# A change to a kernel

A Trainium2 kernel in raw Bass. Each change is traced through the code before it is run; then its result is given, and at the end why.

## The inputs

From the reference program:

~~~python
kernel_name = 'mk_flamingo_gated_d4_seqx_r8_b4f111'
~~~

The reference program's inputs, by name, type and shape:

~~~text
x: float32 [16, 128, 128]
ctx_1024: float32 [16, 128, 128]
mask_BxS2_bk0: bool [16, 128]
mask_Bx1xSxS2_ik1: int32 [16, 1, 128, 128]
mask_Bx1x1xS2_ik0: int32 [16, 1, 1, 128]
g_xattn: float32 [4]
g_ffn: float32 [4]
L0_xattn_ln_x_g: float32 [128]
L0_xattn_ln_x_b: float32 [128]
L0_xattn_ln_l_g: float32 [128]
L0_xattn_ln_l_b: float32 [128]
L0_xattn_q_gamma: float32 [64]
L0_xattn_k_gamma: float32 [64]
L0_xattn_W_q: float32 [128, 128]
L0_xattn_W_kv: float32 [128, 256]
L0_xattn_W_out: float32 [128, 128]
L0_xattn_b_out: float32 [128]
L0_ffn_gate_weight: float32 [16, 128]
L0_ffn_expert_up: float32 [16, 128, 64]
L0_ffn_expert_down: float32 [16, 64, 128]
L0_ffn_shared_up: float32 [128, 256]
L0_ffn_shared_down: float32 [256, 128]
L1_xattn_Wq: float32 [128, 1024]
L1_xattn_Wk: float32 [128, 1024]
L1_xattn_Wv: float32 [128, 1024]
L1_xattn_Wo: float32 [1024, 128]
L1_xattn_bo: float32 [128]
L1_ffn_W_fc: float32 [512, 128]
L1_ffn_b_fc: float32 [512]
L1_ffn_A_fc: float32 [16, 128]
L1_ffn_B_fc: float32 [512, 16]
L1_ffn_W_proj: float32 [128, 512]
L1_ffn_b_proj: float32 [128]
L1_ffn_A_proj: float32 [16, 512]
L1_ffn_B_proj: float32 [128, 16]
L2_xattn_Wq: float32 [128, 128]
L2_xattn_bq: float32 [128]
L2_xattn_Wk: float32 [128, 128]
L2_xattn_bk: float32 [128]
L2_xattn_Wv: float32 [128, 128]
L2_xattn_bv: float32 [128]
L2_xattn_Wo: float32 [128, 128]
L2_xattn_bo: float32 [128]
L2_ffn_gate_w: float32 [8, 128]
L2_ffn_expert_w: float32 [8, 128, 128]
L2_ffn_expert_b: float32 [8, 128]
L2_ffn_combine_w: float32 [128, 128]
L3_xattn_wq: float32 [128, 128]
L3_xattn_bq: float32 [128]
L3_xattn_wk: float32 [128, 128]
L3_xattn_bk: float32 [128]
L3_xattn_wv: float32 [128, 128]
L3_xattn_bv: float32 [128]
L3_xattn_wo: float32 [128, 128]
L3_xattn_bo: float32 [128]
L3_ffn_gate_weight: float32 [32, 128]
L3_ffn_e_score_correction_bias: float32 [32]
L3_ffn_experts_gate_up: float32 [32, 128, 128]
L3_ffn_experts_down: float32 [32, 128, 64]
L3_ffn_shared_gate_w: float32 [128, 128]
L3_ffn_shared_up_w: float32 [128, 128]
L3_ffn_shared_down_w: float32 [128, 128]
~~~

## The kernel

This version passes the check below. Parts that the changes do not touch are left out, as marked.

~~~python
import concourse.bass as bass
from concourse import mybir
from contextlib import ExitStack
F32 = mybir.dt.float32
BF16 = mybir.dt.bfloat16
I32 = mybir.dt.int32
U8 = mybir.dt.uint8
ALU = mybir.AluOpType
ACT = mybir.ActivationFunctionType
AX = mybir.AxisListType
P = 128
NB = 16
T = NB * P
GB = 4
NG = NB // GB
GT = GB * P
LN_EPS = 1e-5
# ... lines 18 to 50 left out
class Kernel:
    def __init__(self, nc, ctx, dram, out):
        self.nc, self.ctx, self.dram, self.out = nc, ctx, dram, out
        self.psum = ctx.enter_context(nc.psum_tensor("psum", [P, 8, 512], F32))
        self.bank = [self.psum[:, i, :] for i in range(8)]
        sb = self.sb
        self.x = sb("x", [P, T])
        self.xnt = sb("xnt", [P, T])
        self.ctx_tok = sb("ctx_tok", [P, T])
        self.ctxt = sb("ctxt", [P, T])
        self.big = [sb(f"big{i}", [P, T]) for i in range(3)]
        self.negb = sb("negb", [P, T])
        self.mask16 = self.negb[:, 0:T // 2].bitcast(BF16)
        self.ident = sb("ident", [P, P])
        self.headmask8 = sb("headmask8", [P, 16])
        self.headmask64 = sb("headmask64", [P, 2])
        self.headmask4 = sb("headmask4", [P, 4])
        self.ones8 = sb("ones8", [P, 4, 32])
        self.ident16 = sb("ident16", [P, P], BF16)
        self.gated_bo = sb("gated_bo", [P, 4, P])
        self.pick = sb("pick", [96, NB, P], BF16)
        self.mask3i = sb("mask3i", [96, P], I32)
        self.mask3f = sb("mask3f", [96, 2, P])
        self.mask3p = sb("mask3p", [96, 2, P], BF16)
        self.cols = sb("cols", [P, NCOL])
        self.rows = sb("rows", [P, NROW])
        self.gate = sb("gate", [P, 8])
        self.gbias = sb("gbias", [P, 8])
        self.minus_half = sb("minus_half", [P, NB])
        self.mv = sb("mv", [P, NB * 2])
        self.bn = sb("bn", [P, 2 * 6])
        self.x_new = sb("x_new", [P, 2, P])
        self.mv_new = sb("mv_new", [P, 2, 2])
        self.rstd = sb("rstd", [P, 5 * NB])
        self.mask0 = sb("mask0", [P, T], U8)
        self.mask2 = sb("mask2", [P, T], I32)
        self.w = {}
        self.sels = sb("sels", [P, 2048], BF16)
        self.combt = sb("combt", [P, T], BF16)
        self.own, self.cleared = [], []
        self.work = sb("work", [P, 13 * 1024])
        self.xn = self.work[:, 0:T]
        self.tail_bias = {0: "b_out0"}
    def sb(self, name, shape, dt=F32):
        return self.ctx.enter_context(self.nc.sbuf_tensor(name, shape, dt))
    def sem(self, name):
        one = self.nc.alloc_semaphore(name)
        self.own.append(one)
        return one
    def stage(self, make, *args, **named):
        self.own = []
        make(self, *args, **named)
        for one in self.own:
            self.nc.gpsimd.sem_clear(one)
        for one in self.cleared:
            self.nc.release_semaphore(one)
        self.cleared = self.own
# ... lines 108 to 130 left out
    def __init__(self, k):
        self.k, self.at = k, 0
    def take(self, words, pattern=None, **sizes):
        a = self.k.work[:, self.at:self.at + words]
        self.at += words
        assert self.at <= 13 * 1024, self.at
        return a.rearrange(pattern, **sizes) if pattern else a
# ... lines 138 to 246 left out
def normalise(k, tag, src, dst, dst_t=None, gain=None, bias=None, stats=False, twice=False, loads=()):
    nc = k.nc
    chain, rooted = k.sem(f"{tag}_chain"), k.sem(f"{tag}_std")
    normed, turned, copied = k.sem(f"{tag}_normed"), k.sem(f"{tag}_turned"), k.sem(f"{tag}_copied")
    mv = k.mv[:, :].rearrange("p (b two) -> p b two", two=2)
    var, std, r, t, r2 = (k.rstd[:, n * NB:(n + 1) * NB] for n in range(5))
    with nc.Block() as block:
# ... lines 254 to 256 left out
        def _(dve):
            done = [0]
            def link(ins):
                done[0] += 1
                ins.then_inc(chain, 1)
                dve.wait_ge(chain, done[0])
            if stats:
                bn = k.work[:, 12 * 1024:12 * 1024 + 6 * NB].rearrange("p (b c) -> p b c", b=NB)
                for b in range(NB):
                    ins = dve.bn_stats(bn[:, b, :], src[:, b * P:(b + 1) * P])
                link(ins)
                for b in range(NB):
                    ins = dve.bn_aggr(mv[:, b, :], bn[:, b, :])
# ... lines 270 to 293 left out
        def _(act):
# ... lines 295 to 299 left out
            if dst_t is not None:
                for g in range(NG):
                    act.wait_ge(turned, g + 1)
                    act.activation(dst_t[:, g * GT:(g + 1) * GT], k.bank[g][:, :], ACT.Identity,
                                   scale=gain if gain is not None else 1.0,
                                   bias=bias if bias is not None else 0.0).then_inc(copied, 1)
# ... lines 306 to 314 left out
def residual(k, dve, sub, b, psum, added, stated, slot, n):
    xb = k.x[:, bass.ds(b * P, P)]
# ... lines 317 to 328 left out
def l0_queries_keys_values(k, lat_t, ctxn_t, qn, kl, kc, v):
    nc, bank = k.nc, k.bank
    a = Arena(k)
    sq = a.take(2 * 3 * P, "p (n c) -> p n c", n=2)
    total, root, inv = (a.take(12, "p (n h) -> p n h", n=2) for _ in range(3))
    normed = a.take(2 * 3 * P, "p (n c) -> p n c", n=2)
    S = {n: k.sem("l0p_" + n) for n in
         ("proj", "sq", "total", "root", "guard", "inv", "scaled", "turn", "copied", "sel")}
# ... lines 337 to 339 left out
    with nc.Block() as block:
# ... lines 341 to 369 left out
        def _(act):
            for n in range(NB + 2):
# ... lines 372 to 385 left out
                if n >= 2:
                    m = n - 2
                    act.wait_ge(S["turn"], m + 1)
                    for part, (dst, gamma) in enumerate(((qn, "q_gamma"), (kl, "k_gamma"),
                                                         (kc, "k_gamma"))):
                        ins = act.activation(dst[:, m * P:(m + 1) * P],
                                             bank[4 + m % 2][:, part * P:(part + 1) * P], ACT.Copy,
                                             scale=k.col(gamma))
# ... lines 394 to 422 left out
def l0_attention(k, qn, kl, kc, v):
    nc, bank, sub = k.nc, k.bank, 0
# ... lines 425 to 431 left out
    on = a.take(P)
    ot = a.take(P)
    yt = a.take(P)
    S = {n: k.sem("l0a_" + n) for n in
         ("qm", "score", "mask", "max", "exp", "turn", "pt", "pv", "inv", "on", "tail1", "ot",
          "proj", "yt", "tail2", "added", "stated")}
    per = 2
# ... lines 439 to 441 left out
    with nc.Block() as block:
# ... lines 443 to 480 left out
        def _(act):
            def step(i, j):
# ... lines 483 to 491 left out
                if at := back(i, j, 3, per, NB // per):
                    n, c = num(*at), at[1]
                    act.wait_ge(S["turn"], n + 1)
                    wait_count(act, S["pv"], n - 1)
                    act.activation(probt[:, c, :], bank[2 + c][:, :], ACT.Copy).then_inc(S["pt"], 1)
                if at := back(i, j, 0, per, NB // per):
                    n, c = num(*at), at[1]
                    wait_count(act, S["score"], n - 1)
                    for h in range(2):
                        act.activation(qm[:, c, h, :], qn[:, bass.ds(n * P, P)], ACT.Copy,
                                       scale=k.headmask64[:, h:h + 1]).then_inc(S["qm"], 1)
# ... lines 503 to 506 left out
        def _(dve):
            def step(i, j):
                if at := back(i, j, 1, per, NB // per):
# ... lines 510 to 512 left out
                    dve.tensor_tensor(s[:, :, 0:P], s[:, :, 0:P],
                                      k.negb[:, bass.ds(n * P, P)].unsqueeze(1).broadcast_to([P, 2, P]),
                                      ALU.add).then_inc(S["mask"], 1)
# ... lines 516 to 518 left out
                if at := back(i, j, 3, per, NB // per):
                    n, c = num(*at), at[1]
                    dve.wait_ge(S["exp"], (n + 1) * 2)
                    dve.reciprocal(rinv[:, c, :], rsum[:, c, :]).then_inc(S["inv"], 1)
                if at := back(i, j, 4, per, NB // per):
                    n, c = num(*at), at[1]
                    dve.wait_ge(S["inv"], n + 1)
                    dve.wait_ge(S["pv"], n + 1)
                    wait_count(dve, S["tail1"], n)
                    dve.tensor_tensor(on.rearrange("p (h c) -> p h c", h=2),
                                      bank[4][:, 0:P].rearrange("p (h c) -> p h c", h=2),
                                      rinv[:, c, :].unsqueeze(2).broadcast_to([P, 2, 64]), ALU.mult)\
                       .then_inc(S["on"], 1)
                tail.dve_add(dve, back(i, j, 7, per, NB // per))
            peeled(dve, NB // per, per, step, 8)
class Tail:
    def __init__(self, k, S, sub, num, on, ot, yt, wo, proj_bank):
        self.k, self.S, self.sub, self.num = k, S, sub, num
        self.on, self.ot, self.yt, self.wo = on, ot, yt, wo
        self.turned, self.proj, self.back = k.bank[5], k.bank[proj_bank], k.bank[7]
    def pe_turn(self, pe, at):
        if at:
            n, S = self.num(*at), self.S
            pe.wait_ge(S["on"], n + 1)
            wait_count(pe, S["ot"], n)
            if self.proj is self.turned:
                wait_count(pe, S["yt"], n)
            pe.transpose(self.turned[:, 0:P], self.on, self.k.ident[:, :]).then_inc(S["tail1"], 1)
    def act_turn(self, act, at):
        if at:
# ... lines 549 to 551 left out
            act.activation(self.ot, self.turned[:, 0:P], ACT.Copy).then_inc(S["ot"], 1)
    def pe_project(self, pe, at):
        if at:
            n, S = self.num(*at), self.S
            pe.wait_ge(S["ot"], n + 1)
# ... lines 557 to 559 left out
    def act_project(self, act, at):
        if at:
# ... lines 562 to 564 left out
            act.activation(self.yt, self.proj[:, 0:P], ACT.Identity, scale=k.gate[:, sub:sub + 1],
                           bias=k.gbias[:, sub:sub + 1]).then_inc(S["yt"], 1)
    def pe_back(self, pe, at):
        if at:
            n, S = self.num(*at), self.S
            pe.wait_ge(S["yt"], n + 1)
            wait_count(pe, S["added"], n)
            pe.transpose(self.back[:, 0:P], self.yt, self.k.ident[:, :]).then_inc(S["tail2"], 1)
    def dve_add(self, dve, at):
        if at:
# ... lines 575 to 580 stand in the diff
    qt = a.take(2 * GT, "p (n c) -> p n c", n=2)
    kt = a.take(2 * GT, "p (n c) -> p n c", n=2)
    vr = a.take(2 * GT, "p (n c) -> p n c", n=2)
# ... lines 584 to 589 left out
    ot = a.take(2 * P, "p (n c) -> p n c", n=2)
    bn = a.take(6)
    wq, wk, wv, wo = (k.w[n] for n in names)
# ... lines 593 to 599 stand in the diff
    def filled(b):
        return 3 + sum(fills(n) is not None for n in range(b))
# ... lines 602 to 604 left out
    with nc.Block() as block:
        @block.tensor
        def _(pe):
            pe.wait_ge(k.late[weights_of], k.late_count[weights_of])
            def project(g, which, out):
                s = slice(g * GT, (g + 1) * GT)
                if which == 0:
                    mm = pe.matmul(out[:, :], wk[:, :], k.ctxt[:, s], start=True, stop=True)
                elif which == 1:
                    mm = pe.matmul(out[:, :], wq[:, :], k.xnt[:, s], start=True, stop=True)
# ... lines 615 to 620 left out
            def score(b):
                c, q = b % 2, qt[:, (b // GB) % 2, (b % GB) * P:(b % GB + 1) * P]
                for half in range(2):
                    if b:
                        pe.wait_ge(S["sub"], 2 * b - 1 + half)
                    for g in (2 * half, 2 * half + 1):
                        lhs, rhs = mask_rows(b)
                        pe.matmul(bank[g][:, :].rearrange("p (i c) -> p i c", i=4), lhs,
                                  rhs.unsqueeze(1).broadcast_to([rhs.shape[0], 4, P]),
                                  start=True, stop=False)
                pe.wait_ge(S["q"], b // GB + 1)
                pe.wait_ge(S["km"], b + 1)
                for g in range(4):
                    r = slice(32 * g, 32 * g + 32)
                    mm = pe.matmul(bank[g][:, :], q[r, :], km[r, c, :, :].rearrange("p i c -> p (i c)"),
                                   start=False, stop=True)
                mm.then_inc(S["score"], 1)
            def turn(b, g):
                n = 4 * b + g
                if g % 2 == 0:
                    pe.wait_ge(S["exp"], 2 * b + g // 2 + 1)
                if n >= 2:
                    pe.wait_ge(S["pt"], n - 1)
                for i in range(4):
                    h = 4 * g + i
                    mm = pe.transpose(bank[4 + g % 2][:, i * P:(i + 1) * P],
                                      prob[:, b % 2, h * P:(h + 1) * P], k.ident[:, :])
                mm.then_inc(S["turn"], 1)
            def gather(b):
                pe.wait_ge(S["vp"], b + 1)
                if b:
                    pe.wait_ge(S["on"], b)
                for g in range(4):
                    pe.wait_ge(S["pt"], 4 * b + g + 1)
                    for i in range(4):
                        r, h = slice(32 * i, 32 * i + 32), 4 * g + i
# ... lines 657 to 664 left out
                mm.then_inc(S["pv"], 1)
            def out(b, fills_before):
                pe.wait_ge(S["on"], b + 1)
                if b:
                    pe.wait_ge(S["added"], b)
# ... lines 670 to 677 left out
            for b in range(NB + 1):
                if b < NB:
                    score(b)
                if b:
                    turn(b - 1, 0)
                    if at := fills(b):
                        if b >= 3:
                            pe.wait_ge(S["added"], b - 2)
                        elif b == 1:
                            pe.wait_ge(S["v"], 1)
                        if at[1] > 0:
                            pe.wait_ge(S["kq"[at[1] - 1]], at[0] + 1)
# ... lines 690 to 700 stand in the diff
            pool.memset(vp[:, :, :], 0.0).then_inc(S["zero"], 1)
            for b in range(NB + 1):
                if b < NB:
                    if b % GB == 0:
                        pool.wait_ge(S["k"], b // GB + 1)
                    if b >= 2:
                        pool.wait_ge(S["score"], b - 1)
                    kb = kt[:, (b // GB) % 2, (b % GB) * P:(b % GB + 1) * P]
                    pool.tensor_tensor(km[:, b % 2, :, :], kb.unsqueeze(1).broadcast_to([P, 4, P]),
                                       k.headmask4[:, :].unsqueeze(2).broadcast_to([P, 4, P]),
                                       ALU.mult).then_inc(S["km"], 1)
                if b:
                    m = b - 1
                    if m % GB == 0:
                        pool.wait_ge(S["v"], m // GB + 1)
                    if m == 0:
                        pool.wait_ge(S["zero"], 1)
                    if m >= 2:
                        pool.wait_ge(S["pv"], m - 1)
                    src = vr[:, (m // GB) % 2, (m % GB) * P:(m % GB + 1) * P]
                    pool.tensor_tensor(scatter(vp[:, m % 2, :]),
                                       src.rearrange("p (g i c) -> p g i c", g=4, i=4),
                                       bv.rearrange("p (g i c) -> p g i c", g=4, i=4),
# ... lines 724 to 732 stand in the diff
                if which == 0:
                    act.activation(kt[:, g % 2, :], src[:, :], ACT.Identity, bias=bias_k).then_inc(S["k"], 1)
                elif which == 1:
                    act.activation(qt[:, g % 2, :], src[:, :], ACT.Identity, scale=scale, bias=bias_q)\
                       .then_inc(S["q"], 1)
                else:
                    act.activation(vr[:, g % 2, :], src[:, :], ACT.Copy).then_inc(S["v"], 1)
            for n, src in enumerate((bank[4], bank[5], bank[7])):
# ... lines 741 to 746 stand in the diff
                    act.activation(p, p, ACT.Exp).then_inc(S["exp"], 1)
                for g in range(4):
                    act.wait_ge(S["turn"], 4 * b + g + 1)
                    act.activation(probt[:, g, :], bank[4 + g % 2][:, :], ACT.Copy).then_inc(S["pt"], 1)
# ... lines 751 to 761 stand in the diff
                dve.wait_ge(S["added"], b + 1)
                dve.bn_stats(bn, xb).then_inc(S["stated"], 1)
                dve.wait_ge(S["stated"], 2 * b + 1)
                dve.bn_aggr(k.mv[:, 2 * b:2 * b + 2], bn).then_inc(S["stated"], 1)
            def normalise_of(b):
                dve.wait_ge(S["pv"], b + 1)
                dve.reciprocal(rinv, bank[6][:, P:2 * P]).then_inc(S["inv"], 1)
                dve.wait_ge(S["inv"], b + 1)
# ... lines 770 to 776 stand in the diff
                    s = psum[:, 2 * half:2 * half + 2, :].rearrange("p n (i c) -> p (n i) c", i=4)
                    dve.tensor_reduce(nmax[:, b % 2, 8 * half:8 * half + 8], s, AX.X, ALU.max, negate=True)\
                       .then_inc(S["max"], 1)
                if b >= 2:
                    dve.wait_ge(S["turn"], 4 * (b - 1))
                for half in range(2):
                    s = psum[:, 2 * half:2 * half + 2, :].rearrange("p n (i c) -> p (n i) c", i=4)
                    dve.wait_ge(S["max"], 2 * b + half + 1)
                    dve.tensor_tensor(prob[:, b % 2, half * 1024:(half + 1) * 1024]
                                      .rearrange("p (h c) -> p h c", c=P), s,
                                      nmax[:, b % 2, 8 * half:8 * half + 8].unsqueeze(2)
                                      .broadcast_to([P, 8, P]), ALU.add).then_inc(S["sub"], 1)
# ... lines 789 to 795 left out
def wide_attention(k, tag, out_t, loads):
    nc, bank, psum, sub = k.nc, k.bank, k.psum, 2
# ... lines 798 to 806 left out
    bn = a.take(6)
    ot = k.big[2][:, :].rearrange("p (n c) -> p n c", n=2)
# ... lines 809 to 815 stand in the diff
    def q_src(u):
        return (k.xnt if u < NB else out_t)[:, tokens(u)]
    def k_src(u):
        return (k.ctxt if u < NB else out_t)[:, tokens(u)]
    def v_src(u):
        return (k.ctxt if u < NB else k.xnt)[:, tokens(u)]
    with nc.Block() as block:
        load_into_free(k, block, loads)
        @block.tensor
        def _(pe):
# ... lines 826 to 834 left out
            def score(u, half):
                if u:
                    pe.wait_ge(S["sub"], 2 * u - 1 + half)
                pe.wait_ge(S["kq"], 4 * u + 4)
# ... lines 839 to 844 left out
            def turn(u, half):
                pe.wait_ge(S["norm"], 2 * u + half + 1)
                for t in (2 * half, 2 * half + 1):
                    if t == 0:
                        pe.wait_ge(S["v"], 2 * u + 2)
                    elif t == 1 and u:
                        pe.wait_ge(S["ot"], 2 * u)
                    elif t > 1:
                        pe.wait_ge(S["pt"], 4 * u + t - 1)
                    for n in range(4):
                        c, r = 2 * t + n // 2, n % 2
                        mm = pe.transpose(bank[4 + t % 2][:, n * P:(n + 1) * P],
                                          prob[:, u % 2, 8 * half + 4 * r + c % 4, :], k.ident[:, :])
                    mm.then_inc(S["turn"], 1)
            def gather(u, half):
                out = bank[6 - half]
                pe.wait_ge(S["pt"], 4 * u + 2 * half + 2)
                if half == 0:
# ... lines 863 to 868 stand in the diff
                    t, n = 2 * half + c // 2, 2 * (c % 2)
                    for r in range(2):
# ... lines 871 to 874 left out
                mm.then_inc(S["pv"], 1)
            def project(u):
                pe.wait_ge(S["ot"], 2 * u + 2)
                if u + 1 == U:
                    pe.wait_ge(S["read"], u)
                for c in range(8):
                    one, other = wo[:, c * P:(c + 1) * P], ot[:, u % 2, c * P:(c + 1) * P]
                    if u >= NB:
                        one, other = other, one
                    mm = pe.matmul(bank[6][:, 0:P], one, other, start=(c == 0), stop=(c == 7))
# ... lines 885 to 887 left out
            for u in range(U + 2):
                ahead = u + 1 < U
                if u < U:
                    score(u, 0)
# ... lines 892 to 897 stand in the diff
                    fill(u + 1, 0, bank[7])
                if 1 <= u <= U:
                    turn(u - 1, 0)
                if ahead:
                    pe.wait_ge(S["kq"], 4 * u + 5)
                    fill(u + 1, 1, bank[7])
                if 1 <= u <= U:
                    turn(u - 1, 1)
                if ahead:
                    pe.wait_ge(S["kq"], 4 * u + 6)
                    fill(u + 1, 2, bank[7])
                if ahead:
                    if u:
                        pe.wait_ge(S["pt"], 4 * u - 1)
                    fill(u + 1, 3, bank[4])
                if 1 <= u <= U:
                    gather(u - 1, 0)
                    gather(u - 1, 1)
                if u < U:
                    if ahead:
                        pe.wait_ge(S["kq"], 4 * u + 7)
                    else:
                        pe.wait_ge(S["v"], 2 * u - 1)
                    fill_values(u, 0, bank[7])
                    if ahead:
                        pe.wait_ge(S["kq"], 4 * u + 8)
# ... lines 924 to 941 stand in the diff
                act.wait_ge(S["fill"], 4 * u + n + 1)
                at = slice((n % 2) * 512, (n % 2) * 512 + 512)
                if n < 2:
                    act.activation(kt[:, u % 2, at], src[:, :], ACT.Copy).then_inc(S["kq"], 1)
                else:
                    act.activation(qt[:, u % 2, at], src[:, :], ACT.Copy, scale=0.125).then_inc(S["kq"], 1)
# ... lines 948 to 951 left out
            def keep_turned(u, t):
                act.wait_ge(S["turn"], 4 * u + t + 1)
                act.activation(probt[:, t, :], bank[4 + t % 2][:, :], ACT.Copy).then_inc(S["pt"], 1)
            def keep_gathered(u, half):
                act.wait_ge(S["pv"], 2 * u + half + 1)
                act.activation(ot[:, u % 2, half * 512:(half + 1) * 512], bank[6 - half][:, :], ACT.Copy)\
                   .then_inc(S["ot"], 1)
            for n in range(4):
                evict(0, n, bank[4 + n])
            for u in range(U + 1):
# ... lines 962 to 969 stand in the diff
                if ahead:
                    evict(u + 1, 1, bank[7])
# ... lines 972 to 974 left out
                if ahead:
                    evict(u + 1, 2, bank[7])
                if u < U:
                    exponential(u, 1)
                if ahead:
                    evict(u + 1, 3, bank[4])
                if behind:
                    keep_gathered(u - 1, 0)
                    keep_gathered(u - 1, 1)
                if u < U:
                    for j, src in enumerate((bank[7], bank[4])):
# ... lines 986 to 991 stand in the diff
                dve.wait_ge(S["score"], 2 * u + half + 1)
                s = psum[:, 2 * half:2 * half + 2, :].rearrange("p n (i c) -> p (n i) c", i=4)
                h = slice(8 * half, 8 * half + 8)
                dve.tensor_reduce(nmax[:, u % 2, h], s, AX.X, ALU.max, negate=True).then_inc(S["max"], 1)
                if u >= 2:
                    dve.wait_ge(S["turn"], 4 * (u - 2) + 2 * half + 2)
                dve.wait_ge(S["max"], 2 * u + half + 1)
                dve.tensor_tensor(prob[:, u % 2, h, :], s,
                                  nmax[:, u % 2, h].unsqueeze(2).broadcast_to([P, 8, P]), ALU.add)\
                   .then_inc(S["sub"], 1)
            def total(u, half):
                h = slice(8 * half, 8 * half + 8)
                dve.wait_ge(S["exp"], 2 * u + half + 1)
                dve.tensor_reduce(rsum[:, u % 2, h], prob[:, u % 2, h, :], AX.X, ALU.add).then_inc(S["sum"], 1)
                dve.wait_ge(S["sum"], 2 * u + half + 1)
                dve.reciprocal(rinv[:, u % 2, h], rsum[:, u % 2, h]).then_inc(S["inv"], 1)
            def finish(u):
                b = u % NB
                dve.wait_ge(S["out"], u + 1)
                if u < NB:
                    dve.scalar_tensor_tensor(out=out_t[:, tokens(u)], in0=bank[6][:, 0:P], scalar=k.col("bo1"),
                                             in1=k.xnt[:, tokens(u)], op0=ALU.add, op1=ALU.add)\
# ... lines 1014 to 1026 stand in the diff
                    maximum(u, 1)
                if u >= 2:
                    finish(u - 2)
                if u < U:
# ... lines 1031 to 1047 left out
class Route:
    NONE, MARK = -3e38, 3e38
    def __init__(self, k, a, tag, E, groups, top_groups, top, kind, gate_w, rbias=None, factor=1.0):
        self.k, self.E, self.G, self.top_groups, self.top = k, E, groups, top_groups, top
        self.kind, self.gate_w, self.rbias, self.factor = kind, gate_w, rbias, factor
        def take(n, words=NB):
            return a.take(words * n, "p (t e) -> p t e", t=words)
        self.st = a.take(GT)
        self.s, self.w, self.low = take(E), take(E), take(E)
        self.base = take(E) if rbias is not None else self.s
        self.v = take(E + 8 - top)
        self.rep = take(E + 8 - top)
        if groups:
            spare = 8 - top_groups if groups >= 8 else 0
            self.gsc, self.grep = take(groups + spare), take(groups + spare)
            self.gmask = take(groups)
            self.tmp = [take(groups) for _ in range(4)]
        self.tot, self.best = a.take(NB), take(8)
        self.parts = a.take((3 * NB * E + 1) // 2).bitcast(BF16).rearrange("p (t q e) -> p t q e", t=NB, q=3)
        self.S = {n: k.sem(f"{tag}_" + n) for n in
                  ("logit", "st", "turn", "chain", "shift", "exp", "parts", "turn2", "comb")}
    def logits(self, pe):
        k, S = self.k, self.S
# ... lines 1071 to 1074 left out
    def turn(self, pe):
        k, S = self.k, self.S
        pe.wait_ge(S["st"], 1)
        for c in range(GB):
            mm = pe.transpose(k.bank[5][:, c * P:(c + 1) * P], self.st[:, c * P:(c + 1) * P], k.ident[:, :])
        mm.then_inc(S["turn"], 1)
    def turn_back(self, pe, g):
        k, S, rows = self.k, self.S, 3 * self.E
# ... lines 1083 to 1091 left out
        k, S = self.k, self.S
# ... lines 1093 to 1098 left out
    def keep(self, act, g):
        k, S, rows = self.k, self.S, 3 * self.E
        act.wait_ge(S["turn2"], g + 1)
        act.activation(k.combt[0:rows, g * GT:(g + 1) * GT], k.bank[7][0:rows, :], ACT.Copy)\
           .then_inc(S["comb"], 1)
    def choose(self, dve):
        k, S, E, G, best = self.k, self.S, self.E, self.G, self.best
# ... lines 1106 to 1108 left out
        def link(ins):
            done[0] += 1
            ins.then_inc(S["chain"], 1)
            dve.wait_ge(S["chain"], done[0])
        def wide(x, n):
            return x.unsqueeze(2).broadcast_to([P, NB, n])
        def mark(marked, val, n, count):
            for b in range(NB):
                ins = dve.max(best[:, b, :], val[:, b, 0:n])
# ... lines 1118 to 1120 left out
            for b in range(NB):
                ins = dve.match_replace(marked[:, b, :], best[:, b, :], val[:, b, :], self.MARK)
            link(ins)
        def ranked(val, out, count, cmp, rank):
            for e in range(G):
                ins = dve.memset(rank[:, :, e:e + 1], float(G - 1 - e))
# ... lines 1127 to 1138 left out
        for c in range(GB):
            ins = dve.tensor_copy(s[:, c::GB, :], k.bank[5][:, c * P:(c + 1) * P]
# ... lines 1141 to 1153 left out
        else:
# ... lines 1155 to 1174 left out
            for b in range(0, NB, 4):
                ins = dve.tensor_tensor(v[:, b:b + 4, 0:E].rearrange("p t (g s) -> p t g s", s=gs),
# ... lines 1177 to 1191 left out
def feed_forward(k, tag, sub, tiles, function, ahead, lags, one_down=False, routing=None, spare=(), bias=None,
                 requantise=None, joint=False):
    nc, bank = k.nc, k.bank
# ... lines 1195 to 1208 left out
    if not last_sub:
        xn = a.take(2 * GT, "p (n c) -> p n c", n=2)
        bn, mv = a.take(6 * GB, "p (b c) -> p b c", b=GB), a.take(2 * NB, "p (b c) -> p b c", b=NB)
        var, rstd, t = a.take(NB), a.take(NB), a.take(NB)
# ... lines 1213 to 1216 left out
    S = {n: k.sem(f"{tag}_" + n) for n in
         ("up", "up2", "act", "second", "prod", "sel", "made", "summed", "down", "comb", "biased", "added",
          "stated", "aggr", "chain", "rstd", "normed", "turned", "kept", "stored")}
# ... lines 1220 to 1228 left out
    turned = bank[7] if second or routed else bank[3]
# ... lines 1230 to 1245 left out
    with nc.Block() as block:
        @block.tensor
        def _(pe):
# ... lines 1249 to 1297 left out
            def turn(g):
                pe.wait_ge(S["normed"], g + 1)
                if g:
                    pe.wait_ge(S["kept"], g)
                for b in range(GB):
                    mm = pe.transpose(turned[:, b * P:(b + 1) * P], xn[:, g % 2, b * P:(b + 1) * P],
                                      k.ident[:, :])
                mm.then_inc(S["turned"], 1)
# ... lines 1306 to 1328 left out
        def _(act):
            def activate(n):
# ... lines 1331 to 1333 left out
                act.activation(ring[n % R], bank[n % 2][:, :], function,
                               bias=tiles[j][1] if tiles[j][1] is not None else 0.0).then_inc(S["act"], 1)
# ... lines 1336 to 1355 left out
        def _(dve):
# ... lines 1357 to 1368 left out
            def add(g):
                xg = k.x[:, g * GT:(g + 1) * GT]
# ... lines 1371 to 1375 left out
            def statistics(g):
                dve.wait_ge(S["added"], g + 1)
                for b in range(GB):
                    ins = dve.bn_stats(bn[:, b, :], k.x[:, (g * GB + b) * P:(g * GB + b + 1) * P])
                ins.then_inc(S["stated"], 1)
                dve.wait_ge(S["stated"], g + 1)
                for b in range(GB):
                    ins = dve.bn_aggr(mv[:, g * GB + b, :], bn[:, b, :])
                ins.then_inc(S["aggr"], 1)
            def normalise_group(g):
# ... lines 1386 to 1388 left out
                for b in range(GB):
                    dst = xn[:, g % 2, b * P:(b + 1) * P]
                    ins = dve.tensor_scalar(dst, k.x[:, (g * GB + b) * P:(g * GB + b + 1) * P],
# ... lines 1392 to 1408 left out
        def _(pool):
# ... lines 1410 to 1426 left out
            def reciprocal_root(n):
                g0, g1 = roots[n]
                done = [5 * n]
                of = slice(g0 * GB, g1 * GB)
                def link(ins):
                    done[0] += 1
                    ins.then_inc(S["chain"], 1)
                    pool.wait_ge(S["chain"], done[0])
# ... lines 1435 to 1440 left out
                pool.tensor_tensor(rstd[:, of], rstd[:, of], t[:, of], ALU.mult).then_inc(S["rstd"], g1 - g0)
            if bias is not None:
                xv = k.x[:, :].rearrange("p (b c) -> p b c", b=NB)
# ... lines 1444 to 1462 left out
class Requantise:
    def __init__(self, k, a, bank):
        self.k, self.bank = k, bank
        self.peak, self.allpeak, self.per_step, self.step_size, self.spread = (a.take(2) for _ in range(5))
        self.ones, self.turned_max = a.take(P), a.take(2)[0:2, 0:1]
        self.q = a.take(512)
        self.chain, self.peaked, self.reduced, self.lora = (
            k.sem("l1w_" + n) for n in ("chain", "peak", "reduced", "lora"))
        self.weights = (k.w["wfc"], k.w["wproj"])
        self.done = 0
    def link(self, dve, ins):
        self.done += 1
        ins.then_inc(self.chain, 1)
        dve.wait_ge(self.chain, self.done)
    def vector(self, dve, m):
        k, bank, q, step_size, per_step = self.k, self.bank, self.q, self.step_size, self.per_step
# ... lines 1479 to 1512 left out
    def tensor(self, pe, m):
        k, bank = self.k, self.bank
        if m == 6:
            pe.wait_ge(self.peaked, 2)
            pe.transpose(bank[0:2, 0:P], self.peak, k.ident[:, :]).then_inc(self.reduced, 1)
# ... lines 1518 to 1521 left out
        elif m == 13:
            pe.wait_ge(self.chain, 2)
            pe.matmul(bank[:, :], k.w["afc"][:, :], k.w["bfct"][:, :], start=True, stop=True).then_inc(self.lora, 1)
        elif m == 19:
            pe.wait_ge(self.chain, 10)
# ... lines 1527 to 1530 left out
def build(nc, dram, out, stages=8):
    ctx = ExitStack()
    with ctx:
# ... lines 1534 to 1540 left out
        k.stage(normalise, "n_ctx", k.ctx_tok, k.ctx_tok, ctxn, k.col("ln_x_g"), k.col("ln_x_b"), stats=True)
        k.stage(normalise, "n_lat", k.x, k.xn, lat, k.col("ln_l_g"), k.col("ln_l_b"), stats=True,
                twice=True)
        qn, kl, kc = k.big[0], k.big[1], k.ctx_tok
        k.stage(l0_queries_keys_values, lat, ctxn, qn, kl, kc, v0)
        k.stage(l0_attention, qn, kl, kc, v0)
        if stages > 1:
            k.stage(normalise, "n1", k.x, k.xn, k.xnt)
# ... lines 1549 to 1551 left out
            k.stage(feed_forward, "f0", 1, tiles, ACT.Silu, ahead=20, lags=(1, 3, 4), requantise=Requantise, spare=(k.ctx_tok, *k.big),
                    routing=dict(E=16, groups=4, top_groups=2, top=4, kind="sigmoid", gate_w=w["gate0"],
                                 factor=2.5))
        g3u3 = [(w["g3"], dram["g3"]), (w["u3"], dram["u3"])]
# ... lines 1556 to 1562 stand in the diff
        if stages > 4:
            k.stage(small_head_attention, "a2", 4, ("wq2", "wk2", "wv2", "wo2"), k.col("bq2"), k.col("bk2"),
# ... lines 1565 to 1571 stand in the diff
                    spare=(k.big[0], k.big[2], k.negb),
                    routing=dict(E=8, groups=None, top_groups=None, top=2, kind="softmax", gate_w=w["gate2"]))
        if stages > 6:
            k.stage(small_head_attention, "a3", 6, ("wq3", "wk3", "wv3", "wo3"), k.col("bq3"), k.col("bk3"),
# ... lines 1576 to 1582 stand in the diff
            k.stage(feed_forward, "f3", 7, tiles, ACT.Silu, ahead=16, lags=(0, 0, 0),
                    spare=(k.big[0], k.big[2], k.negb, k.ctxt),
                    routing=dict(E=32, groups=8, top_groups=4, top=6, kind="sigmoid", gate_w=w["gate3"],
# ... lines 1586 to 1645 left out
def kernel(**inputs):
# ... lines 1647 to 1651 left out
    dram = {n[3:]: nc.dram_tensor(n, v.shape, mybir.dt.from_np(v.dtype), kind="ExternalInput").ap()
# ... lines 1653 to 1658 left out
~~~

## The check

Each version is built for the chip and then run in the instruction-level simulator with its race detector on. The run must end, and the outputs must be finite and agree with the reference within bounds. A version can fail by a data race, a semaphore race, a deadlock, NaN or inf, wrong values, a read of memory that it has not written, or a refusal by the build. The simulator fills memory that was never written with NaN and refuses most reads of bytes that still belong to an earlier tile.

## Change 1, to the kernel above

~~~diff
--- before.py
+++ after.py
@@ -575,6 +575,52 @@
             n, S = self.num(*at), self.S
             dve.wait_ge(S["tail2"], n + 1)
             residual(self.k, dve, self.sub, n, self.back[:, 0:P], S["added"], S["stated"], 0, n)
+class NormalisedTail:
+    def __init__(self, k, a, S, out, per):
+        self.k, self.S, self.out, self.per = k, S, out, per
+        self.xn = a.take(2 * P * per, "p (n c) -> p n c", n=2)
+        self.mv = k.mv[:, :].rearrange("p (b two) -> p b two", two=2)
+        self.var, self.r, self.t, self.nr, self.nm = (k.rstd[:, n * NB:(n + 1) * NB] for n in range(5))
+        self.links = 0
+    def link(self, pool, ins):
+        self.links += 1
+        ins.then_inc(self.S["chain"], 1)
+        pool.wait_ge(self.S["chain"], self.links)
+    def root(self, pool, n):
+        S, of = self.S, slice(n * self.per, (n + 1) * self.per)
+        var, r, t, nr, nm = (one[:, of] for one in (self.var, self.r, self.t, self.nr, self.nm))
+        pool.wait_ge(S["stated"], 2 * (n + 1) * self.per)
+        self.link(pool, pool.tensor_scalar(var, self.mv[:, of, 1], LN_EPS, None, ALU.add))
+        self.link(pool, pool.tensor_tensor(r, var, self.k.minus_half[:, of], ALU.pow))
+        self.link(pool, pool.tensor_tensor(t, r, r, ALU.mult))
+        self.link(pool, pool.tensor_tensor(t, t, var, ALU.mult))
+        self.link(pool, pool.tensor_scalar(t, t, 0.5, -1.5, ALU.mult, ALU.add))
+        self.link(pool, pool.tensor_tensor(nr, r, t, ALU.mult))
+        pool.tensor_scalar(r, nr, -1.0, None, ALU.mult)
+        pool.tensor_tensor(nm, self.mv[:, of, 0], nr, ALU.mult).then_inc(S["root"], 1)
+    def scale(self, act, n):
+        S = self.S
+        act.wait_ge(S["root"], n + 1)
+        if n >= 2:
+            act.wait_ge(S["turned"], n - 1)
+        for i in range(self.per):
+            b = n * self.per + i
+            ins = act.activation(self.xn[:, n % 2, i * P:(i + 1) * P], self.k.x[:, b * P:(b + 1) * P], ACT.Identity,
+                                 scale=self.r[:, b:b + 1], bias=self.nm[:, b:b + 1])
+        ins.then_inc(S["normed"], 1)
+    def turn(self, pe, n):
+        S = self.S
+        pe.wait_ge(S["normed"], n + 1)
+        if n:
+            pe.wait_ge(S["kept"], n)
+        for i in range(self.per):
+            mm = pe.transpose(self.out[:, i * P:(i + 1) * P], self.xn[:, n % 2, i * P:(i + 1) * P],
+                              self.k.ident[:, :])
+        mm.then_inc(S["turned"], 1)
+    def keep(self, act, n):
+        S, w = self.S, self.per * P
+        act.wait_ge(S["turned"], n + 1)
+        act.activation(self.k.xnt[:, n * w:(n + 1) * w], self.out[:, 0:w], ACT.Copy).then_inc(S["kept"], 1)
 def small_head_attention(k, tag, sub, names, bias_q, bias_k, bv, bo, mask_rows, set_mask, weights_of, selectors):
     nc, bank, psum = k.nc, k.bank, k.psum
     a = Arena(k)
@@ -593,7 +639,8 @@
     scale = 8.0 ** -0.5
     S = {n: k.sem(f"{tag}_" + n) for n in
          ("setup", "stepped", "zero", "proj", "k", "q", "v", "km", "vp", "score", "max", "sub", "exp", "turn", "pt", "pv",
-          "inv", "on", "out", "added", "stated", "xb", "sel")}
+          "inv", "on", "out", "added", "stated", "xb", "sel", "chain", "root", "normed", "turned", "kept")}
+    after = NormalisedTail(k, a, S, bank[6][:, 2 * P:], 2)
     def fills(b):
         g, r = divmod(b, GB)
         return (g + 1, r - 1) if 1 <= r <= 3 and g + 1 < NG else None
@@ -690,11 +737,15 @@
                         project(*at, bank[7])
                     turn(b - 1, 1)
                     turn(b - 1, 2)
+                    if b >= 6 and b % 2 == 0:
+                        after.turn(pe, (b - 6) // 2)
                     if b >= 2:
                         out(b - 2, filled(b + 1))
                     turn(b - 1, 3)
                     gather(b - 1)
+            after.turn(pe, NB // 2 - 2)
             out(NB - 1, filled(NB))
+            after.turn(pe, NB // 2 - 1)
         @block.gpsimd
         def _(pool):
             xv = k.x[:, :].rearrange("p (b c) -> p b c", b=NB)
@@ -724,9 +775,13 @@
                                        ALU.add).then_inc(S["vp"], 1)
                 if b >= 5 and (b - 5) % 2 == 0 and b < 13:
                     selector_piece(pool, k, *selectors, S["sel"], (b - 5) // 2)
-                if b == 0:
-                    pool.tensor_tensor(xv, xv, bo.unsqueeze(1).broadcast_to([P, NB, P]), ALU.add)\
+                if b < NG:
+                    xg = xv[:, b * GB:(b + 1) * GB, :]
+                    pool.tensor_tensor(xg, xg, bo.unsqueeze(1).broadcast_to([P, GB, P]), ALU.add)\
                         .then_inc(S["xb"], 1)
+                if b >= 4 and b % 2 == 0:
+                    after.root(pool, (b - 4) // 2)
+            after.root(pool, NB // 2 - 1)
         @block.scalar
         def _(act):
             def evict(g, which, src):
@@ -741,6 +796,8 @@
                 act.wait_ge(S["proj"], n + 1)
                 evict(0, n, src)
             for b in range(NB):
+                if b >= 5 and b % 2 == 1:
+                    after.scale(act, (b - 5) // 2)
                 for half in range(2):
                     act.wait_ge(S["sub"], 2 * b + half + 1)
                     p = prob[:, b % 2, half * 1024:(half + 1) * 1024]
@@ -751,11 +808,18 @@
                     if g == 0 and (at := fills(b + 1)):
                         act.wait_ge(S["proj"], filled(b + 1) + 1)
                         evict(*at, bank[7])
+                    if g == 3 and b >= 5 and b % 2 == 1:
+                        after.keep(act, (b - 5) // 2)
+            for n in (NB // 2 - 2, NB // 2 - 1):
+                after.scale(act, n)
+                after.keep(act, n)
         @block.vector
         def _(dve):
             gate = k.gate[:, sub:sub + 1]
             def residual_of(b):
                 xb = k.x[:, b * P:(b + 1) * P]
+                if b % GB == 0:
+                    dve.wait_ge(S["xb"], b // GB + 1)
                 dve.wait_ge(S["out"], b + 1)
                 dve.scalar_tensor_tensor(out=xb, in0=bank[7][:, 0:P], scalar=gate, in1=xb, op0=ALU.mult,
                                          op1=ALU.add).then_inc(S["added"], 1)
@@ -770,7 +834,6 @@
                 dve.tensor_tensor(ot[:, b % 2, :], bank[6][:, 0:P], rinv, ALU.mult).then_inc(S["on"], 1)
             dve.wait_ge(k.late[weights_of], k.late_count[weights_of])
             set_mask(dve, S["stepped"], S["setup"])
-            dve.wait_ge(S["xb"], 1)
             for b in range(NB):
                 dve.wait_ge(S["score"], b + 1)
                 for half in range(2):
@@ -809,7 +872,8 @@
     wq, wk, wv, wo = (k.w[n] for n in ("wq1", "wk1", "wv1", "wo1"))
     S = {n: k.sem(f"{tag}_" + n) for n in
          ("xb", "fill", "fillv", "kq", "v", "score", "max", "sub", "exp", "sum", "inv", "norm", "turn",
-          "pt", "pv", "ot", "out", "read", "stated")}
+          "pt", "pv", "ot", "out", "read", "stated", "chain", "root", "normed", "turned", "kept")}
+    after = NormalisedTail(k, a, S, bank[6][:, P:], 1)
     U = 2 * NB
     def tokens(u):
         return slice((u % NB) * P, (u % NB + 1) * P)
@@ -863,6 +927,8 @@
                     pe.wait_ge(S["v"], 2 * u + 2)
                     if u:
                         pe.wait_ge(S["read"], u)
+                    if u >= NB + 3:
+                        pe.wait_ge(S["kept"], u - NB - 2)
                 else:
                     pe.wait_ge(S["pt"], 4 * u + 4)
                 for c in range(4):
@@ -892,6 +958,8 @@
                     score(u, 1)
                 if u >= 2:
                     project(u - 2)
+                if u >= NB + 4:
+                    after.turn(pe, u - NB - 4)
                 if ahead:
                     if u:
                         pe.wait_ge(S["v"], 2 * u - 1)
@@ -924,18 +992,27 @@
                     else:
                         pe.wait_ge(S["pt"], 4 * u - 1)
                     fill_values(u, 1, bank[4])
+            for b in (NB - 2, NB - 1):
+                after.turn(pe, b)
         @block.gpsimd
         def _(pool):
             xv = k.x[:, :].rearrange("p (b c) -> p b c", b=NB)
-            pool.tensor_tensor(xv, xv, k.gated_bo[:, 2, :].unsqueeze(1).broadcast_to([P, NB, P]), ALU.add)\
-                .then_inc(S["xb"], 1)
-            for u in range(U):
+            for u in range(U + 2):
+                if u >= U:
+                    after.root(pool, u - NB - 2)
+                    continue
                 for half in range(2):
                     pool.wait_ge(S["inv"], 2 * u + half + 1)
                     h = slice(8 * half, 8 * half + 8)
                     pool.tensor_tensor(prob[:, u % 2, h, :], prob[:, u % 2, h, :],
                                        rinv[:, u % 2, h].unsqueeze(2).broadcast_to([P, 8, P]), ALU.mult)\
                         .then_inc(S["norm"], 1)
+                if 4 <= u < 4 + NG:
+                    xg = xv[:, (u - 4) * GB:(u - 3) * GB, :]
+                    pool.tensor_tensor(xg, xg, k.gated_bo[:, 2, :].unsqueeze(1).broadcast_to([P, GB, P]), ALU.add)\
+                        .then_inc(S["xb"], 1)
+                if u >= NB + 2:
+                    after.root(pool, u - NB - 2)
         @block.scalar
         def _(act):
             def evict(u, n, src):
@@ -962,8 +1039,12 @@
                 ahead, behind = u + 1 < U, u >= 1
                 if u < U:
                     exponential(u, 0)
+                if u >= NB + 3:
+                    after.scale(act, u - NB - 3)
                 if ahead:
                     evict(u + 1, 0, bank[7])
+                if u >= NB + 4:
+                    after.keep(act, u - NB - 4)
                 if behind:
                     keep_turned(u - 1, 0)
                     keep_turned(u - 1, 1)
@@ -986,6 +1067,10 @@
                         act.wait_ge(S["fillv"], 2 * u + j + 1)
                         act.activation(v[:, u % 2, j * 512:(j + 1) * 512], src[:, :], ACT.Copy)\
                            .then_inc(S["v"], 1)
+            after.keep(act, NB - 3)
+            for b in (NB - 2, NB - 1):
+                after.scale(act, b)
+                after.keep(act, b)
         @block.vector
         def _(dve):
             def maximum(u, half):
@@ -1014,13 +1099,14 @@
                        .then_inc(S["read"], 1)
                     return
                 xb = k.x[:, tokens(u)]
+                if b % GB == 0:
+                    dve.wait_ge(S["xb"], b // GB + 1)
                 dve.scalar_tensor_tensor(out=xb, in0=bank[6][:, 0:P], scalar=k.gate[:, sub:sub + 1], in1=xb,
                                          op0=ALU.mult, op1=ALU.add).then_inc(S["read"], 1)
                 dve.wait_ge(S["read"], u + 1)
                 dve.bn_stats(bn, xb).then_inc(S["stated"], 1)
                 dve.wait_ge(S["stated"], 2 * b + 1)
                 dve.bn_aggr(k.mv[:, 2 * b:2 * b + 2], bn).then_inc(S["stated"], 1)
-            dve.wait_ge(S["xb"], 1)
             for u in range(U + 2):
                 if u < U:
                     maximum(u, 0)
@@ -1556,7 +1642,6 @@
         if stages > 2:
             k.stage(wide_attention, "ab1", k.big[0], g3u3)
         if stages > 3:
-            k.stage(normalise, "n3", k.x, k.xn, k.xnt)
             tiles = [(cut("wfc", j), k.cols[:, C_BFC + j:C_BFC + j + 1], None, None, cut("wproj", j))
                      for j in range(4)]
             k.stage(feed_forward, "f1", 3, tiles, ACT.Gelu, ahead=2, lags=(1, 3, 4), bias=k.gated_bo[:, 3, :])
@@ -1565,7 +1650,6 @@
                     k.rows[:, R_BV2:R_BV2 + P], k.gated_bo[:, 0, :], k.full_mask_rows, k.set_full_mask, 2,
                     (8, 128))
         if stages > 5:
-            k.stage(normalise, "n5", k.x, k.xn, k.xnt)
             tiles = [(cut("ew2", j), k.cols[:, C_EB + j:C_EB + j + 1], None,
                       k.sels[:, j * P:(j + 1) * P], w["comb2"][:, :]) for j in range(8)]
             k.stage(feed_forward, "f2", 5, tiles, ACT.Silu, ahead=16, lags=(1, 4, 5), joint=True, one_down=True,
@@ -1576,7 +1660,6 @@
                     k.rows[:, R_BV3:R_BV3 + P], k.gated_bo[:, 1, :], k.key_mask_rows, k.set_key_mask, 3,
                     (32, 64))
         if stages > 7:
-            k.stage(normalise, "n7", k.x, k.xn, k.xnt)
             tiles = [(cut("g3", j), None, cut("u3", j), k.sels[:, j * P:(j + 1) * P], cut("down3", j))
                      for j in range(16)]
             tiles += [(w["sg3"][:, :], None, w["su3"][:, :], None, w["sd3"][:, :])]
~~~

### Trace

1. The hunks in order.
- A new class `NormalisedTail` takes `xn` from the arena and uses `k.mv`, `k.rstd`, `k.xnt`, and the semaphores chain, root, normed, turned, kept.
- `small_head_attention` builds it on `bank[6][:, 2 * P:]` with `per` 2. It adds calls in the PE, Pool and ACT streams, splits the `xb` add into four groups, and moves the DVE `xb` wait into `residual_of`.
- `wide_attention` builds it on `bank[6][:, P:]` with `per` 1. `gather` gains a `kept` wait, and the Pool loop grows to U + 2 with the adds at u = 4..7.
- `build` drops the stages n3, n5 and n7.

2. Does anything now leave `xnt` unwritten for the feed-forward stages? In the small version `keep` writes `n * w:(n + 1) * w` with w = 256, n = 0..7, which is all 2048 columns. In the wide version w = 128, n = 0..15, also 2048. Whether a stage after n3 depended on `k.xn` is not printed; the printed calls pass only `k.xnt` onwards.

3. Small version, indices. Pool calls `root((b - 4) // 2)` at b = 4, 6, .., 16, giving n = 0..6, then n = 7 after the loop. ACT scales n = 0..5 at b = 5, 7, .., 15, then 6 and 7. PE turns 0..5 at b = 6..16, then 6, then 7 after `out(NB - 1, ...)`. Every n occurs once on each engine.

4. Small version, can it block? Root n waits for `stated` 4(n + 1), which needs residuals up to 2n + 1. For n = 0 that needs `out(1)` at PE b = 3, with vp(2) and km(3) issued in Pool b = 3, before root 0 in Pool b = 4. Middle, n = 3: residual 7, `out(7)` at PE b = 9, and Pool root at b = 10. Last, n = 7: residual 15 follows `out(15)`, which PE reaches after `after.turn(6)`; that needs root 6 only. ACT's `keep(n)` at b = 2n + 5 comes after its g = 3 copy, and PE's turn n stands in PE b = 2n + 6 before `turn(b - 1, 3)`. No cycle appears.

5. Wide version, indices. Pool roots: u = 18..33 gives 0..15. ACT scales at u = 19..32 give 0..13, then 14 and 15. Keeps at u = 20..32 give 0..12, then `keep(NB - 3)` = 13, then 14 and 15. PE turns at u = 20..33 give 0..13, then 14 and 15. Complete.

6. Wide version, can it block? `gather(19, 0)` stands in PE u = 20 and waits for `kept` 1. Turn 0 was issued earlier in PE u = 20, and ACT's `keep(0)` is in ACT u = 20 after exponential(20, 0) and evict(21, 0), both fed by earlier PE work of that trip. `gather(31, 0)` waits for 13, and keep 12 is at ACT u = 32. Root 15 waits for `stated` 32, from finish(31). No cycle.

7. Does `keep` overwrite `xnt` still needed? In wide, `v_src(u)` for u ≥ 16 reads block u − 16 at PE trip u, and block n is rewritten at ACT trip n + 20, behind a transpose that PE issued at trip n + 20. In small, group g's queries are projected in trips before 4g, while its first rewrite, n = 2g, is at PE trip 4g + 6. Both are ordered through `turned`.

8. Is the split `xb` add safe? `dve.wait_ge(S["xb"], b // GB + 1)` precedes the read-modify-write of block 4g. The Pool adds complete in trips 0..3 (small) or 4..7 (wide, whose first `x` update is `finish(16)`). The scale waits for `root`, behind `stated`, behind `added` or `read`.

9. `root` ends with `pool.tensor_scalar(r, nr, ...)` without an increment, and `nm` carries it. Each Q7 core takes its instructions in turn on its own 16 partitions, so r on a core precedes nm there. The dependent steps use `link`, and the operands are all SBUF.

10. Arena growth is 512 and 256 words. The totals depend on lines left out, so no sum can be formed.

11. Bank 6 in wide. Who touches it near `after.turn`? At PE u = 20: `project(18)` writes `bank[6][:, 0:P]` and presumably raises `out` (those lines are left out). Next is `after.turn(pe, 0)`, a transpose into `bank[6][:, P:2P]`, waiting only for `normed` 1. On DVE, `finish(18)` waits `dve.wait_ge(S["out"], u + 1)` and reads `in0=bank[6][:, 0:P]`. So the read of bank 6 and the transpose's write of bank 6 both become ready after the same `project`. Does any wait order them? `normed` 1 comes from root 0, hence `stated` 2, which is finish(16). `kept` 0 adds nothing. PE waits for `read` 19 only in `gather(19, 0)`, later in the trip. Nothing orders them.

12. Does the column split help? The bytes are disjoint, 0:128 against 128:256. The Trainium skill (PSUM) states that a TensorE write and a VectorE read in one bank and quadrant at once raise PSUM_COLLISION, disjoint columns included, and it asks for guarding by bank. All four quadrants are touched by both. The pattern repeats at every trip 20..33; at 33, `project(31)` and `after.turn(13)` stand against `finish(31)`.

13. Bank 6 in small. At PE b = 6, `after.turn(0)` writes columns 256:512. ACT's `keep(0)` reads them after `pt` 24. PE's `gather(5)` waits for `on` 5 and then for `pt` 21, 22, .. before writing columns 0:256, and has no wait on `kept`. So an ACT read and PE writes of bank 6 are unordered too. `normalise_of` reads bank 6 on DVE as well, and `after.turn` stands before `out`'s wait on `on`.

14. Could `start` flags spoil a sum? The transposes clear bits of bank 6 between complete groups: `project` has issued its c = 7 before `after.turn`, and the small one stands outside `gather`. Values hold by this reading.

15. Weighing. Order, indices and values close; the bank sharing does not. The small version's gather against `keep` and the wide version's `finish` against the transpose are both unordered, in one bank. A detector that compares only bytes would let them through, which is the main doubt. The first stage to meet it is wide attention at u = 20, since it runs before a2. The forecast is a PSUM bank conflict.

Verdict before the run: it fails with a data race (chance of passing: 42 in 100).

### Result

The version failed with a data race.

~~~text
PsumBankConflict: PSUM bank conflict (core 0): DVE READ(psum) and the earlier PE WRITE(psum) both use PSUM bank 6, partitions 0-31, and nothing orders them: the earlier instruction is PE instruction #2136 and engine DVE is only synchronized with PE instructions through #2135.
Prior Instruction I-5089 :  PE Matmult wait:S[ab1_normed]>=1 out=[dt.float32@psum_set+3200:[[4096, 128], [1, 128]]] in=[dt.float32@ident_set:[[128, 128], [1, 128]], dt.float32@work_set+12390:[[13312, 128], [1, 128]]] start_tensor_calc=True stop_tensor_calc=True is_transpose=True tile_size=(128, 128) tile_position=(0, 0)  update:S[ab1_turned]++1
Current Instruction I-8077 : DVE TensorScalarPtr wait:S[ab1_out]>=19 out=[dt.float32@x_set+256:[[2048, 128], [1, 128]]] in=[dt.float32@psum_set+3072:[[4096, 128], [1, 128]], dt.float32@gate_set+2:[[8, 128], [1, 1]], dt.float32@x_set+256:[[2048, 128], [1, 128]]] op0=AluOpType.mult reverse0=False op1=AluOpType.add reverse1=False apply_transpose=False is_tensor_scalar_addr=False is_scalar_tensor_tensor=True is_tensor_tensor_scan=False negate_second_output=False  update:S[ab1_read]++1
~~~

## Trying a fix

Step 11 found it: I-5089 is turn 0 (PE #2136, `ab1_normed` >= 1, `psum_set+3200`); I-8077 is `finish(18)` (`ab1_out` >= 19, `psum_set+3072`). PE must wait for `read` `u - 1` first. Step 13's small version needs `on` before the transpose and `kept` before `gather`.

~~~diff
--- before.py
+++ after.py
@@ -696,4 +696,6 @@
             def gather(b):
                 pe.wait_ge(S["vp"], b + 1)
+                if b >= 5 and b % 2 == 1:
+                    pe.wait_ge(S["kept"], (b - 3) // 2)
                 if b:
                     pe.wait_ge(S["on"], b)
@@ -738,12 +740,12 @@
                     turn(b - 1, 1)
                     turn(b - 1, 2)
+                    if b >= 2:
+                        out(b - 2, filled(b + 1))
                     if b >= 6 and b % 2 == 0:
                         after.turn(pe, (b - 6) // 2)
-                    if b >= 2:
-                        out(b - 2, filled(b + 1))
                     turn(b - 1, 3)
                     gather(b - 1)
+            out(NB - 1, filled(NB))
             after.turn(pe, NB // 2 - 2)
-            out(NB - 1, filled(NB))
             after.turn(pe, NB // 2 - 1)
         @block.gpsimd
@@ -960,4 +962,5 @@
                     project(u - 2)
                 if u >= NB + 4:
+                    pe.wait_ge(S["read"], u - 1)
                     after.turn(pe, u - NB - 4)
                 if ahead:
~~~

In wide attention `finish(u - 2)` needs only scores and a projection already issued, so the `read` wait can be met. In the small version `out` waits for `on` before each moved transpose, and `gather(5)` to `gather(15)` wait for `kept` 1 to 6, each after the turns that ACT needs. No space is added. The remaining risks are bank 6 uses or waits in left-out lines, and a later-stage fault that this one hid. Chance of passing: 83 in 100.

The patched version passed the check.

The run confirms that the two added waits and the two moves together pass; no hunk was run alone, and the patched version was not run on a chip. The patch cures the fault. It gives up the overlap of the `finish` read with the PE work behind the transpose, and in the small version that of `keep` with `gather`. The forecast's "`gather(5)` to `gather(15)`" means the odd numbers, six waits. The forecast's "needs only scores and a projection already issued" is too narrow: DVE reaches `finish(u - 2)` behind `maximum`, which also waits for `turn`, and `finish` waits for `xb` at the first block of each group. Lines 1031 to 1047, with the rest of the DVE trip, are left out; that the wait can be met rests on the run, which ended.

## Why change 1 failed

The deciding rule is that two engines may not touch one bank and quadrant at once, disjoint columns included; it comes from the Trainium skill on PSUM. Before the change, the next bank 6 write after `project` was `gather`, behind its `read` wait. A run on a chip could go wrong whenever the two accesses overlap: for that case the skill reports PSUM_COLLISION and mostly wrong data for colliding reads.

The trace in hindsight. Steps 11 and 12 decided it.

Step 7 is false twice. "block n is rewritten at ACT trip n + 20" holds for n = 0..12; blocks 13, 14 and 15 are kept after the loop. "its first rewrite, n = 2g, is at PE trip 4g + 6" fails for g = 3: that gives 18, but the loop ends at 16 and turn 6 follows it. Its conclusion stands. Step 4's trips for `keep(n)` and turn n likewise hold only for n = 0..5; 6 and 7 come after the loops. Step 2's "the printed calls pass only `k.xnt` onwards" is also inexact: the normalise calls n1, n3, n5 and n7 take both `k.xn` and `k.xnt`, and the printed feed-forward calls pass neither.

The result settles step 15's doubt: for these two instructions the checker compares the PSUM bank, not only bytes. Step 13's small-version conflicts were reported by no run, and they rest partly on left-out lines: the writes of `gather` (lines 657 to 664) and the place of `normalise_of` on DVE (lines 789 to 795). The patched version orders both. Step 11's raise of `out` rested on left-out PE lines, and the run agrees with it. Step 10 left space open; the build got through.

To carry over. When a change puts a new tile in spare columns of a PSUM bank already in use, check that waits order each access to the new tile against every access by another engine to the same bank and 32-partition quadrant, whatever the columns, reads against reads included. A wait that stands after the new write in its engine's stream does not hold that write back.
